# A change to a kernel

A Trainium2 kernel in raw Bass. Each change is traced through the code before it is run; then its result is given, and at the end why.

## The inputs

From the reference program:

~~~python
kernel_name = 'mk_gnn_preln_d1_gnn_r8_0f360e'
_drawn_inputs = setup_inputs
def setup_inputs(seed: int=0):
    np.random.seed(seed)
    _w = jnp.asarray
    def _rec_inputs():
        import jax
        import jax.numpy as jnp
        _gk = jax.random.key(seed)
        x = -0.0009044 + 1 * jax.random.normal(jax.random.fold_in(_gk, 1), (12500, 16), jnp.float32)
        src = jax.random.randint(jax.random.fold_in(_gk, 2), (400000,), 0, 12500, jnp.int32)
        dst = jnp.minimum((12500 * jax.random.uniform(jax.random.fold_in(_gk, 3), (400000,)) ** 2.0).astype(jnp.int32), 99999)
        _o = jnp.argsort(dst, stable=True)
        src = src[_o]
        dst = dst[_o]
        edge_attr_64 = -2.32664e-05 + 0.999985 * jax.random.normal(jax.random.fold_in(_gk, 12), (400000, 64), jnp.float32)
        edge_weight1 = jax.random.uniform(jax.random.fold_in(_gk, 13), (400000, 1), jnp.float32, 0.0, 1)
        return (x, src, dst, edge_attr_64, edge_weight1)
    x, src, dst, edge_attr_64, edge_weight1 = _rec_inputs()
    def _L0_gnn_setup():
        import jax, jax.numpy as jnp
        import numpy as np
        N_NODES = 12500
        N_EDGES = 800000
        H = 16
        RF_DIM = 64
        key = jax.random.key(seed)
        ks = jax.random.split(key, 7)
        feat = jax.random.normal(ks[0], (N_NODES, H), dtype=jnp.float32)
        review_feat = jax.random.normal(ks[1], (N_EDGES, RF_DIM), dtype=jnp.float32)
        edge_w = jax.random.uniform(ks[2], (N_EDGES, 1), dtype=jnp.float32)
        src_idx = jax.random.randint(ks[3], (N_EDGES,), 0, N_NODES, dtype=jnp.int32)
        dst_idx = jax.random.randint(ks[4], (N_EDGES,), 0, N_NODES, dtype=jnp.int32)
        b1 = float(np.sqrt(6.0 / (H + H)))
        W_node = jax.random.uniform(ks[5], (H, H), minval=-b1, maxval=b1, dtype=jnp.float32)
        b2 = float(np.sqrt(6.0 / (H + RF_DIM)))
        W_review = jax.random.uniform(ks[6], (H, RF_DIM), minval=-b2, maxval=b2, dtype=jnp.float32)
        return {'feat': feat, 'review_feat': review_feat, 'edge_w': edge_w, 'src_idx': src_idx, 'dst_idx': dst_idx, 'W_node': W_node, 'W_review': W_review}
    _L0_gnn_all = _L0_gnn_setup()
    _L0_gnn_in = {k: v for k, v in _L0_gnn_all.items() if k in ('W_node', 'W_review')}
    del _L0_gnn_all
    return {'x': x, 'src': src, 'dst': dst, 'edge_attr_64': edge_attr_64, 'edge_weight1': edge_weight1, 'L0_gnn_W_node': _L0_gnn_in['W_node'], 'L0_gnn_W_review': _L0_gnn_in['W_review']}
def setup_inputs(seed=0):
    import zlib
    import numpy as np
    out = dict(_drawn_inputs(seed))
    spreads = {}
    factors = {}
    for name, (base, spread) in spreads.items():
        noise = np.random.default_rng([zlib.crc32(name.encode()), seed]).standard_normal(out[name].shape)
        drawn = base * np.exp(spread * noise) if base else spread * noise
        out[name] = jnp.asarray(drawn.astype(out[name].dtype))
    for name, factor in factors.items():
        out[name] = (out[name] * factor).astype(out[name].dtype)
    return out
~~~

## The kernel

This version passes the check below.

~~~python
from contextlib import ExitStack
import concourse.bass as bass
from concourse import mybir
ALU = mybir.AluOpType
ACT = mybir.ActivationFunctionType
AX = mybir.AxisListType
F32 = mybir.dt.float32
I32 = mybir.dt.int32
P = 128
J = 5
S = 5
T = S * J
GROUP = J * P
CHUNK = S * GROUP
WINDOW = 64
EPS = 1e-5
def bass_gnn_preln(
    nc: bass.Bass,
    x: bass.AP,
    src: bass.AP,
    dst: bass.AP,
    edge_attr: bass.AP,
    edge_weight: bass.AP,
    w_node: bass.AP,
    w_review: bass.AP,
    out: bass.AP,
):
    N, H = x.shape
    E, R = edge_attr.shape
    F = R + H
    C = E // CHUNK
    NP = N // C
    assert E == C * CHUNK and C <= P and N == C * NP and F <= P
    h_table = nc.dram_tensor("h_table", (N, H), F32, kind="Internal").ap()
    base_dram = nc.dram_tensor("base_dram", (2, C * S), F32, kind="Internal").ap()
    BANK = 512
    QUAD = 4
    parts = [(k, min(QUAD, T - k)) for k in range(0, T, QUAD)]
    NB = BANK // H
    out_parts = [(i, min(NB, NP - i)) for i in range(0, NP, NB)]
    with ExitStack() as ctx:
        def sb(name, shape, dt=F32):
            return ctx.enter_context(nc.sbuf_tensor(name, shape, dt))
        def sem(name):
            return ctx.enter_context(nc.semaphore(name))
        x_sb = sb("x_sb", [C, NP, H])
        xc = sb("xc", [C, NP, H])
        sq = sb("sq", [C, NP, H])
        stat = sb("stat", [C, 4, NP])
        ident = sb("ident", [P, P])
        iota_i = sb("iota_i", [P, WINDOW], I32)
        iota = sb("iota", [P, WINDOW])
        w_rows = sb("w_rows", [H, F])
        w_cols = sb("w_cols", [F, H])
        src_i = sb("src_i", [C, CHUNK], I32)
        dst_i = sb("dst_i", [C, CHUNK], I32)
        src_f = sb("src_f", [C, CHUNK])
        dst_f = sb("dst_f", [C, CHUNK])
        wgt_f = sb("wgt_f", [C, CHUNK])
        span = sb("span", [C, 3, S])
        span_row = sb("span_row", [1, 2, C * S])
        reach = sb("reach", [1, 1])
        reach_i = sb("reach_i", [1, 1], I32)
        base_row = sb("base_row", [1, C * S], I32)
        src_t = sb("src_t", [P, C, T], I32)
        rel_t = sb("rel_t", [P, C, T])
        wgt_t = sb("wgt_t", [P, C, T])
        idx = sb("idx", [P, S, J], I32)
        vals = sb("vals", [P, S, J, F])
        sel = sb("sel", [P, S, J, WINDOW])
        acc = sb("acc", [F, N + WINDOW])
        out_sb = sb("out_sb", [C, NP * H])
        banks = [ctx.enter_context(nc.psum_tensor(f"bank{i}", [P, BANK], F32)) for i in range(8)]
        seg = banks[:S]
        turn = banks[S:]
        x_in = sem("x_in")
        src_in = sem("src_in")
        dst_in = sem("dst_in")
        wgt_in = sem("wgt_in")
        w_in = sem("w_in")
        ident_zero = sem("ident_zero")
        ident_done = sem("ident_done")
        iota_made = sem("iota_made")
        chain = sem("chain")
        var_done = sem("var_done")
        std_done = sem("std_done")
        h_done = sem("h_done")
        h_stored = sem("h_stored")
        src_float = sem("src_float")
        rel_done = sem("rel_done")
        span_done = sem("span_done")
        span_out = sem("span_out")
        span_in = sem("span_in")
        reach_done = sem("reach_done")
        turned = sem("turned")
        src_placed = sem("src_placed")
        rel_placed = sem("rel_placed")
        wgt_placed = sem("wgt_placed")
        w_turned = sem("w_turned")
        w_placed = sem("w_placed")
        ea_in = [sem(f"ea_in{s}") for s in range(S)]
        idx_in = [sem(f"idx_in{s}") for s in range(S)]
        h_in = [sem(f"h_in{s}") for s in range(S)]
        sel_in = [sem(f"sel_in{s}") for s in range(S)]
        slot_free = [sem(f"slot_free{s}") for s in range(S)]
        slots_begun = sem("slots_begun")
        acc_step = sem("acc_step")
        shifted = sem("shifted")
        all_added = sem("all_added")
        product = sem("product")
        out_done = sem("out_done")
        out_stored = sem("out_stored")
        block = ctx.enter_context(nc.Block())
        def passes_on(eng):
            eng.wait_ge(reach_done, 1)
            far = eng.value_load(reach_i[0:1, 0:1], min_val=0, max_val=N)
            return far // WINDOW + 1
        @block.sync
        def _(sp):
            sp.dma_start(src_i[:], src.rearrange("(c e) -> c e", c=C)).then_inc(src_in, 16)
            sp.dma_start(x_sb[:], x.rearrange("(p i) f -> p i f", p=C)).then_inc(x_in, 16)
            sp.dma_start(dst_i[:], dst.rearrange("(c e) -> c e", c=C)).then_inc(dst_in, 16)
            sp.dma_start(wgt_f[:], edge_weight.rearrange("(c e) o -> c (e o)", c=C)).then_inc(wgt_in, 16)
            sp.dma_start(w_rows[:, 0:R], w_review).then_inc(w_in, 16)
            sp.dma_start(w_rows[:, R:F], w_node).then_inc(w_in, 16)
            sp.wait_ge(h_done, 1)
            sp.dma_start(h_table.rearrange("(p i) f -> p i f", p=C), xc[:]).then_inc(h_stored, 16)
            sp.wait_ge(span_done, 1)
            sp.dma_start(base_dram.rearrange("k (c s) -> c k s", c=C), span[:, 0:2, :]).then_inc(span_out, 16)
            sp.wait_ge(span_out, 16)
            sp.dma_start(span_row[:], base_dram.rearrange("(o k) g -> o k g", o=1)).then_inc(span_in, 16)
            with sp.Fori(0, passes_on(sp)) as ps:
                with sp.Fori(0, C) as c:
                    turn_no = sp.snap(ps * C + c + 1)
                    for s in range(S):
                        sp.wait_ge(slot_free[s], turn_no)
                        rows = edge_attr[bass.ds(c * CHUNK + s * GROUP, GROUP), :]
                        sp.dma_start(vals[:, s, :, 0:R], rows.rearrange("(p j) f -> p j f", j=J)).then_inc(ea_in[s], 16)
            for n, (i, k) in enumerate(out_parts):
                sp.wait_ge(out_done, n + 1)
                sp.dma_start(out.rearrange("(p i) f -> p (i f)", p=C)[:, i * H:(i + k) * H],
                             out_sb[:, i * H:(i + k) * H]).then_inc(out_stored, 16)
            sp.wait_ge(out_stored, 16 * len(out_parts))
        @block.gpsimd
        def _(pool):
            nc.gpsimd.memset(ident[:], 0.0).then_inc(ident_zero, 1)
            pool.wait_ge(ident_zero, 1)
            nc.gpsimd.affine_select(out=ident[:], in_=ident[:], compare_op=ALU.not_equal, fill=1.0, base=0,
                                    pattern=[[-1, P]], channel_multiplier=1).then_inc(ident_done, 1)
            nc.gpsimd.iota(iota_i[:], pattern=[[1, WINDOW]], base=0, channel_multiplier=0).then_inc(iota_made, 1)
            nc.gpsimd.memset(acc[:], 0.0).then_inc(acc_step, 1)
            loops = passes_on(pool)
            pool.wait_ge(h_stored, 16)
            with pool.Fori(0, loops) as ps:
                with pool.Fori(0, C) as c:
                    turn_no = pool.snap(ps * C + c + 1)
                    for s in range(S):
                        pool.wait_ge(idx_in[s], turn_no)
                        pool.sem_inc(slots_begun, 1)
                        for j in range(J):
                            pool.indirect_dma_start(
                                vals[:, s, j, R:F], None, h_table,
                                bass.IndirectOffsetOnAxis(ap=idx[:, s, j:j + 1], axis=0),
                            ).then_inc(h_in[s], 16)
        @block.scalar
        def _(act):
            act.wait_ge(src_in, 16)
            nc.scalar.copy(src_f[:], src_i[:]).then_inc(src_float, 1)
            act.wait_ge(var_done, 1)
            nc.scalar.activation(stat[:, 2, :], stat[:, 1, :], ACT.Sqrt).then_inc(std_done, 1)
            for n, (k, m) in enumerate(parts):
                act.wait_ge(turned, n + 1)
                nc.scalar.copy(src_t[:, :, k:k + m].rearrange("p c k -> p k c"),
                               turn[n % 3][:, 0:m * C].rearrange("p (k c) -> p k c", c=C)).then_inc(src_placed, 1)
            loops = passes_on(act)
            act.wait_ge(src_placed, len(parts))
            with act.Fori(0, loops) as ps:
                with act.Fori(0, C) as c:
                    turn_no = act.snap(ps * C + c + 1)
                    for s in range(S):
                        act.wait_ge(slot_free[s], turn_no)
                        nc.scalar.copy(idx[:, s, :], src_t[:, bass.ds(c, 1), s * J:(s + 1) * J].rearrange("p o j -> p (o j)")
                                       ).then_inc(idx_in[s], 1)
        @block.vector
        def _(dve):
            steps = [0]
            def link(ins):
                steps[0] += 1
                ins.then_inc(chain, 1)
                dve.wait_ge(chain, steps[0])
            dve.wait_ge(x_in, 16)
            link(nc.vector.tensor_reduce(stat[:, 0, :], x_sb[:], AX.X, ALU.add))
            link(nc.vector.tensor_scalar(stat[:, 1, :], stat[:, 0, :], 1.0 / H, None, ALU.mult))
            link(nc.vector.tensor_tensor(xc[:], x_sb[:], stat[:, 1, :].unsqueeze(2).to_broadcast([C, NP, H]), ALU.subtract))
            link(nc.vector.tensor_tensor(sq[:], xc[:], xc[:], ALU.mult))
            link(nc.vector.tensor_reduce(stat[:, 0, :], sq[:], AX.X, ALU.add))
            nc.vector.tensor_scalar(stat[:, 1, :], stat[:, 0, :], 1.0 / H, EPS, ALU.mult, ALU.add).then_inc(var_done, 1)
            dve.wait_ge(std_done, 1)
            link(nc.vector.reciprocal(stat[:, 3, :], stat[:, 2, :]))
            nc.vector.scalar_tensor_tensor(out=xc[:], in0=xc[:], scalar=0.0,
                                           in1=stat[:, 3, :].unsqueeze(2).to_broadcast([C, NP, H]),
                                           op0=ALU.max, op1=ALU.mult).then_inc(h_done, 1)
            dve.wait_ge(dst_in, 16)
            link(nc.vector.tensor_scalar(dst_f[:], dst_i[:], float(N), None, ALU.min))
            by_group = dst_f[:].rearrange("c (s e) -> c s e", s=S)
            link(nc.vector.tensor_reduce(span[:, 0, :], by_group, AX.X, ALU.min))
            link(nc.vector.tensor_reduce(span[:, 2, :], by_group, AX.X, ALU.max))
            nc.vector.tensor_tensor(span[:, 1, :], span[:, 2, :], span[:, 0, :], ALU.subtract).then_inc(span_done, 1)
            nc.vector.tensor_tensor(by_group, by_group, span[:, 0, :].unsqueeze(2).to_broadcast([C, S, GROUP]),
                                    ALU.subtract).then_inc(rel_done, 1)
            dve.wait_ge(iota_made, 1)
            link(nc.vector.tensor_copy(iota[:], iota_i[:]))
            for a, (placed, dest) in enumerate(((rel_placed, rel_t), (wgt_placed, wgt_t))):
                for i, (k, m) in enumerate(parts):
                    n = (a + 1) * len(parts) + i
                    dve.wait_ge(turned, n + 1)
                    nc.vector.tensor_copy(dest[:, :, k:k + m].rearrange("p c k -> p k c"),
                                          turn[n % 3][:, 0:m * C].rearrange("p (k c) -> p k c", c=C)).then_inc(placed, 1)
            dve.wait_ge(w_turned, 1)
            nc.vector.tensor_copy(w_cols[:], turn[0][0:F, 0:H]).then_inc(w_placed, 1)
            dve.wait_ge(span_in, 16)
            link(nc.vector.tensor_copy(base_row[:], span_row[:, 0, :]))
            link(nc.vector.tensor_reduce(reach[:], span_row[:, 1, :], AX.X, ALU.max))
            nc.vector.tensor_copy(reach_i[:], reach[:]).then_inc(reach_done, 1)
            loops = passes_on(dve)
            dve.wait_ge(rel_placed, len(parts))
            dve.wait_ge(wgt_placed, len(parts))
            with dve.Fori(0, loops) as ps:
                with dve.Fori(0, C) as c:
                    turn_no = dve.snap(ps * C + c + 1)
                    step = dve.snap((ps * C + c) * S + 1)
                    dve.wait_ge(acc_step, step)
                    for s in range(S):
                        dve.wait_ge(slot_free[s], turn_no)
                        for j in range(J):
                            k = s * J + j
                            made = nc.vector.tensor_scalar(sel[:, s, j, :], iota[:],
                                                           rel_t[:, bass.ds(c, 1), k:k + 1].rearrange("p o k -> p (o k)"),
                                                           wgt_t[:, bass.ds(c, 1), k:k + 1].rearrange("p o k -> p (o k)"),
                                                           ALU.is_equal, ALU.mult)
                        made.then_inc(sel_in[s], 1)
                    for s in range(S):
                        base = dve.value_load(base_row[0:1, bass.ds(c * S + s, 1)], min_val=0, max_val=N)
                        dve.wait_ge(slot_free[s], turn_no + 1)
                        dve.wait_ge(acc_step, step + s)
                        window = acc[:, bass.ds(base, WINDOW)]
                        nc.vector.tensor_tensor(window, window, seg[s][0:F, 0:WINDOW], ALU.add).then_inc(acc_step, 1)
                nc.vector.tensor_scalar(rel_t[:], rel_t[:], float(WINDOW), None, ALU.subtract).then_inc(shifted, 1)
                nc.vector.tensor_scalar(base_row[:], base_row[:], float(WINDOW), float(N), ALU.add, ALU.min).then_inc(shifted, 1)
                dve.wait_ge(shifted, ps * 2 + 2)
            dve.wait_ge(acc_step, loops * (C * S) + 1)
            nc.vector.tensor_copy(reach[:], reach_i[:]).then_inc(all_added, 1)
            for n, (i, k) in enumerate(out_parts):
                dve.wait_ge(product, n + 1)
                nc.vector.tensor_tensor(out_sb[:, i * H:(i + k) * H], x_sb[:, i:i + k, :].rearrange("p i f -> p (i f)"),
                                        seg[n][0:C, 0:k * H], ALU.add).then_inc(out_done, 1)
        @block.tensor
        def _(pe):
            pe.wait_ge(ident_done, 1)
            for s in range(S):
                pe.sem_inc(slot_free[s], 1)
            n = 0
            for source, ready, count in ((src_f, src_float, 1), (dst_f, rel_done, 1), (wgt_f, wgt_in, 16)):
                pe.wait_ge(ready, count)
                tiles = source[:].rearrange("c (s p j) -> c s j p", s=S, j=J)
                for k, m in parts:
                    if n >= 3:
                        a, i = divmod(n - 3, len(parts))
                        pe.wait_ge((src_placed, rel_placed, wgt_placed)[a], i + 1)
                    for q in range(m):
                        s, j = divmod(k + q, J)
                        last = nc.tensor.transpose(turn[n % 3][:, q * C:(q + 1) * C], tiles[:, s, j, :], ident[0:C, 0:C])
                    last.then_inc(turned, 1)
                    n += 1
            pe.wait_ge(wgt_placed, len(parts))
            pe.wait_ge(w_in, 32)
            nc.tensor.transpose(turn[0][0:F, 0:H], w_rows[:], ident[0:H, 0:H]).then_inc(w_turned, 1)
            loops = passes_on(pe)
            with pe.Fori(0, loops) as ps:
                with pe.Fori(0, C) as c:
                    turn_no = pe.snap(ps * C + c + 1)
                    for s in range(S):
                        pe.wait_ge(sel_in[s], turn_no)
                        pe.wait_ge(ea_in[s], turn_no * 16)
                        pe.wait_ge(h_in[s], turn_no * (16 * J))
                        for j in range(J):
                            last = nc.tensor.matmul(seg[s][0:F, 0:WINDOW], vals[:, s, j, :], sel[:, s, j, :],
                                                    start=(j == 0), stop=(j == J - 1))
                        last.then_inc(slot_free[s], 1)
            pe.wait_ge(w_placed, 1)
            pe.wait_ge(all_added, 1)
            by_rest = acc[:, 0:N].rearrange("f (p i) -> f i p", i=NP)
            for n, (i, k) in enumerate(out_parts):
                for q in range(k):
                    last = nc.tensor.matmul(seg[n][0:C, q * H:(q + 1) * H], by_rest[:, i + q, :], w_cols[:],
                                            start=True, stop=True)
                last.then_inc(product, 1)
_INS = ["x", "src", "dst", "edge_attr_64", "edge_weight1", "L0_gnn_W_node", "L0_gnn_W_review"]
_OUTS = [((12500, 16), "float32")]
def kernel(**inputs):
    import numpy as _np
    import concourse.bacc as _bacc
    from concourse import mybir as _mybir
    from concourse.bass_utils import run_bass_kernel_spmd as _run
    nc = _bacc.Bacc("TRN2", target_bir_lowering=False, num_devices=1)
    arrays, args = {}, []
    for name in _INS:
        a = _np.ascontiguousarray(inputs[name])
        arrays[f"in_{name}_dram"] = a
        args.append(nc.dram_tensor(f"in_{name}_dram", a.shape, _mybir.dt.from_np(a.dtype), kind="ExternalInput").ap())
    for i, (shape, dtype) in enumerate(_OUTS):
        dt = _mybir.dt.from_np(_np.dtype(dtype))
        args.append(nc.dram_tensor(f"out_{i}_dram", shape, dt, kind="ExternalOutput").ap())
    bass_gnn_preln(nc, *args)
    r = _run(nc, [arrays], core_ids=[0])
    got = tuple(r.results[0][f"out_{i}_dram"] for i in range(len(_OUTS)))
    return got[0]
~~~

## The check

Each version is built for the chip and then run in the instruction-level simulator with its race detector on. The run must end, and the outputs must be finite and agree with the reference within bounds. A version can fail by a data race, a semaphore race, a deadlock, NaN or inf, wrong values, a read of memory that it has not written, or a refusal by the build. The simulator fills memory that was never written with NaN and refuses most reads of bytes that still belong to an earlier tile.

## Change 1, to the kernel above

~~~diff
--- before.py
+++ after.py
@@ -6,6 +6,7 @@
 AX = mybir.AxisListType
 F32 = mybir.dt.float32
 I32 = mybir.dt.int32
+F16 = mybir.dt.float16
 P = 128
 J = 5
 S = 5
@@ -14,6 +15,15 @@
 CHUNK = S * GROUP
 WINDOW = 64
 EPS = 1e-5
+PE_TILES = (2, 3, 3, 2, 0)
+HALVES = ((0, 1), (2, 3))
+ORDER = (0, 1, 2, 4, 3)
+G = sum(PE_TILES)
+FIRST = [sum(PE_TILES[:s]) for s in range(S)]
+NBD = 7
+NA = 14
+DIGIT_B = NA * P
+SCALE = 8192.0
 def bass_gnn_preln(
     nc: bass.Bass,
     x: bass.AP,
@@ -31,11 +41,15 @@
     C = E // CHUNK
     NP = N // C
     assert E == C * CHUNK and C <= P and N == C * NP and F <= P
-    h_table = nc.dram_tensor("h_table", (N, H), F32, kind="Internal").ap()
+    assert N <= NBD * DIGIT_B and DIGIT_B <= 2048 and NBD * H * max(PE_TILES) <= 512
+    NPAD = NBD * DIGIT_B
+    h_table = nc.dram_tensor("h_table", (NPAD, H), F32, kind="Internal").ap()
+    low_dram = nc.dram_tensor("low_dram", (C, G * P), F16, kind="Internal").ap()
     base_dram = nc.dram_tensor("base_dram", (2, C * S), F32, kind="Internal").ap()
     BANK = 512
     QUAD = 4
     parts = [(k, min(QUAD, T - k)) for k in range(0, T, QUAD)]
+    high_parts = [(k, min(QUAD, G - k)) for k in range(0, G, QUAD)]
     NB = BANK // H
     out_parts = [(i, min(NB, NP - i)) for i in range(0, NP, NB)]
     with ExitStack() as ctx:
@@ -45,18 +59,28 @@
             return ctx.enter_context(nc.semaphore(name))
         x_sb = sb("x_sb", [C, NP, H])
         xc = sb("xc", [C, NP, H])
-        sq = sb("sq", [C, NP, H])
+        work = sb("work", [P, NP * H])
+        sq = work[0:C, :].rearrange("p (i f) -> p i f", f=H)
+        h_rows = work[:, 0:NPAD // P * H]
+        out_sb = work[0:C, :]
         stat = sb("stat", [C, 4, NP])
         ident = sb("ident", [P, P])
         iota_i = sb("iota_i", [P, WINDOW], I32)
         iota = sb("iota", [P, WINDOW])
         w_rows = sb("w_rows", [H, F])
         w_cols = sb("w_cols", [F, H])
-        src_i = sb("src_i", [C, CHUNK], I32)
-        dst_i = sb("dst_i", [C, CHUNK], I32)
-        src_f = sb("src_f", [C, CHUNK])
-        dst_f = sb("dst_f", [C, CHUNK])
-        wgt_f = sb("wgt_f", [C, CHUNK])
+        arena = sb("arena", [P, 3 * CHUNK])
+        src_f = arena[0:C, 0:CHUNK]
+        dst_f = arena[0:C, CHUNK:2 * CHUNK]
+        wgt_f = arena[0:C, 2 * CHUNK:3 * CHUNK]
+        src_i = src_f.bitcast(I32)
+        dst_i = dst_f.bitcast(I32)
+        hot = []
+        at = 0
+        for groups in HALVES:
+            n = P * sum(PE_TILES[s] for s in groups)
+            hot.append(arena[:, at:at + NA * n // 2].bitcast(F16).rearrange("p (a n) -> p a n", a=NA))
+            at += NA * n // 2
         span = sb("span", [C, 3, S])
         span_row = sb("span_row", [1, 2, C * S])
         reach = sb("reach", [1, 1])
@@ -67,14 +91,45 @@
         wgt_t = sb("wgt_t", [P, C, T])
         idx = sb("idx", [P, S, J], I32)
         vals = sb("vals", [P, S, J, F])
+        hit = sb("hit", [P, S, J, WINDOW], F16)
         sel = sb("sel", [P, S, J, WINDOW])
+        pe_src = vals[0:C].rearrange("p s j f -> p (s j f)")[:, 0:G * P]
+        pe_cut = sel[0:C].rearrange("p s j w -> p (s j w)")[:, 0:G * P]
+        high = sb("high", [C, G * P])
+        low = sb("low", [C, G * P], F16)
+        low_all = sb("low_all", [P, G * P], F16)
+        high_t = sb("high_t", [P, C, G])
+        own_i = sb("own_i", [P, NA], I32)
+        own = sb("own", [P, NA])
+        digit_i = sb("digit_i", [P, NBD], I32)
+        digit = sb("digit", [P, NBD])
+        table = sb("table", [P, NA, 2, NBD * H], F16)
+        zeros = sb("zeros", [P, H])
+        pick = sb("pick", [P, G, NBD])
+        picked_h = sb("picked_h", [P, 2, max(PE_TILES) * NBD * H])
         acc = sb("acc", [F, N + WINDOW])
-        out_sb = sb("out_sb", [C, NP * H])
         banks = [ctx.enter_context(nc.psum_tensor(f"bank{i}", [P, BANK], F32)) for i in range(8)]
         seg = banks[:S]
         turn = banks[S:]
+        found = banks[S:S + 2]
         x_in = sem("x_in")
         src_in = sem("src_in")
+        zeros_made = sem("zeros_made")
+        zeros_stored = sem("zeros_stored")
+        h_back = sem("h_back")
+        low_done = sem("low_done")
+        high_done = sem("high_done")
+        low_stored = sem("low_stored")
+        high_placed = sem("high_placed")
+        table_done = sem("table_done")
+        src_read = sem("src_read")
+        low_in = [sem("low_in_a"), sem("low_in_b")]
+        hot_in = [sem("hot_in_a"), sem("hot_in_b")]
+        found_in = [sem(f"found_in{s}") for s in range(S)]
+        masked = [sem(f"masked{s}") for s in range(S)]
+        pick_in = sem("pick_in")
+        picked = [sem(f"picked{s}") for s in range(S)]
+        hit_in = [sem(f"hit_in{s}") for s in range(S)]
         dst_in = sem("dst_in")
         wgt_in = sem("wgt_in")
         w_in = sem("w_in")
@@ -111,31 +166,53 @@
         out_done = sem("out_done")
         out_stored = sem("out_stored")
         block = ctx.enter_context(nc.Block())
+        def columns(half):
+            start = FIRST[HALVES[half][0]]
+            return slice(P * start, P * (start + sum(PE_TILES[s] for s in HALVES[half])))
         def passes_on(eng):
             eng.wait_ge(reach_done, 1)
             far = eng.value_load(reach_i[0:1, 0:1], min_val=0, max_val=N)
             return far // WINDOW + 1
         @block.sync
         def _(sp):
-            sp.dma_start(src_i[:], src.rearrange("(c e) -> c e", c=C)).then_inc(src_in, 16)
+            sp.dma_start(src_i, src.rearrange("(c e) -> c e", c=C)).then_inc(src_in, 16)
             sp.dma_start(x_sb[:], x.rearrange("(p i) f -> p i f", p=C)).then_inc(x_in, 16)
-            sp.dma_start(dst_i[:], dst.rearrange("(c e) -> c e", c=C)).then_inc(dst_in, 16)
-            sp.dma_start(wgt_f[:], edge_weight.rearrange("(c e) o -> c (e o)", c=C)).then_inc(wgt_in, 16)
+            sp.dma_start(dst_i, dst.rearrange("(c e) -> c e", c=C)).then_inc(dst_in, 16)
+            sp.dma_start(wgt_f, edge_weight.rearrange("(c e) o -> c (e o)", c=C)).then_inc(wgt_in, 16)
             sp.dma_start(w_rows[:, 0:R], w_review).then_inc(w_in, 16)
             sp.dma_start(w_rows[:, R:F], w_node).then_inc(w_in, 16)
             sp.wait_ge(h_done, 1)
-            sp.dma_start(h_table.rearrange("(p i) f -> p i f", p=C), xc[:]).then_inc(h_stored, 16)
+            sp.dma_start(h_table[0:N, :].rearrange("(p i) f -> p i f", p=C), xc[:]).then_inc(h_stored, 16)
+            sp.wait_ge(zeros_made, 1)
+            sp.dma_start(h_table[N:NPAD, :], zeros[0:NPAD - N, :]).then_inc(zeros_stored, 16)
+            sp.wait_ge(h_stored, 16)
+            sp.wait_ge(zeros_stored, 16)
+            sp.dma_start(h_rows.rearrange("p (k f) -> p k f", f=H),
+                         h_table.rearrange("(k p) f -> p k f", p=P)).then_inc(h_back, 16)
             sp.wait_ge(span_done, 1)
             sp.dma_start(base_dram.rearrange("k (c s) -> c k s", c=C), span[:, 0:2, :]).then_inc(span_out, 16)
             sp.wait_ge(span_out, 16)
             sp.dma_start(span_row[:], base_dram.rearrange("(o k) g -> o k g", o=1)).then_inc(span_in, 16)
+            sp.wait_ge(low_done, 1)
+            sp.dma_start(low_dram, low[:]).then_inc(low_stored, 16)
+            sp.wait_ge(low_stored, 16)
+            def load_low(half, chunk):
+                cols = columns(half)
+                sp.dma_start(low_all[:, cols], low_dram[bass.ds(chunk, 1), cols].to_broadcast([P, cols.stop - cols.start])
+                             ).then_inc(low_in[half], 16)
+            load_low(0, 0)
+            load_low(1, 0)
             with sp.Fori(0, passes_on(sp)) as ps:
                 with sp.Fori(0, C) as c:
                     turn_no = sp.snap(ps * C + c + 1)
-                    for s in range(S):
+                    for s in ORDER:
                         sp.wait_ge(slot_free[s], turn_no)
                         rows = edge_attr[bass.ds(c * CHUNK + s * GROUP, GROUP), :]
                         sp.dma_start(vals[:, s, :, 0:R], rows.rearrange("(p j) f -> p j f", j=J)).then_inc(ea_in[s], 16)
+                    next_chunk = sp.snap((c + 1) % C)
+                    for half in range(2):
+                        sp.wait_ge(hot_in[half], turn_no)
+                        load_low(half, next_chunk)
             for n, (i, k) in enumerate(out_parts):
                 sp.wait_ge(out_done, n + 1)
                 sp.dma_start(out.rearrange("(p i) f -> p (i f)", p=C)[:, i * H:(i + k) * H],
@@ -148,16 +225,19 @@
             nc.gpsimd.affine_select(out=ident[:], in_=ident[:], compare_op=ALU.not_equal, fill=1.0, base=0,
                                     pattern=[[-1, P]], channel_multiplier=1).then_inc(ident_done, 1)
             nc.gpsimd.iota(iota_i[:], pattern=[[1, WINDOW]], base=0, channel_multiplier=0).then_inc(iota_made, 1)
+            nc.gpsimd.iota(own_i[:], pattern=[[P, NA]], base=0, channel_multiplier=1).then_inc(iota_made, 1)
+            nc.gpsimd.iota(digit_i[:], pattern=[[DIGIT_B, NBD]], base=0, channel_multiplier=0).then_inc(iota_made, 1)
+            nc.gpsimd.memset(zeros[:], 0.0).then_inc(zeros_made, 1)
             nc.gpsimd.memset(acc[:], 0.0).then_inc(acc_step, 1)
             loops = passes_on(pool)
             pool.wait_ge(h_stored, 16)
             with pool.Fori(0, loops) as ps:
                 with pool.Fori(0, C) as c:
                     turn_no = pool.snap(ps * C + c + 1)
-                    for s in range(S):
+                    for s in ORDER:
                         pool.wait_ge(idx_in[s], turn_no)
                         pool.sem_inc(slots_begun, 1)
-                        for j in range(J):
+                        for j in range(J - PE_TILES[s]):
                             pool.indirect_dma_start(
                                 vals[:, s, j, R:F], None, h_table,
                                 bass.IndirectOffsetOnAxis(ap=idx[:, s, j:j + 1], axis=0),
@@ -165,7 +245,7 @@
         @block.scalar
         def _(act):
             act.wait_ge(src_in, 16)
-            nc.scalar.copy(src_f[:], src_i[:]).then_inc(src_float, 1)
+            nc.scalar.copy(src_f, src_i).then_inc(src_float, 1)
             act.wait_ge(var_done, 1)
             nc.scalar.activation(stat[:, 2, :], stat[:, 1, :], ACT.Sqrt).then_inc(std_done, 1)
             for n, (k, m) in enumerate(parts):
@@ -174,13 +254,21 @@
                                turn[n % 3][:, 0:m * C].rearrange("p (k c) -> p k c", c=C)).then_inc(src_placed, 1)
             loops = passes_on(act)
             act.wait_ge(src_placed, len(parts))
+            act.wait_ge(wgt_placed, len(parts))
             with act.Fori(0, loops) as ps:
                 with act.Fori(0, C) as c:
                     turn_no = act.snap(ps * C + c + 1)
-                    for s in range(S):
+                    for s in ORDER:
                         act.wait_ge(slot_free[s], turn_no)
                         nc.scalar.copy(idx[:, s, :], src_t[:, bass.ds(c, 1), s * J:(s + 1) * J].rearrange("p o j -> p (o j)")
                                        ).then_inc(idx_in[s], 1)
+                    for s in ORDER:
+                        act.wait_ge(hit_in[s], turn_no)
+                        for j in range(J):
+                            k = s * J + j
+                            made = nc.scalar.activation(sel[:, s, j, :], hit[:, s, j, :], ACT.Copy,
+                                                        scale=wgt_t[:, bass.ds(c, 1), k:k + 1].rearrange("p o k -> p (o k)"))
+                        made.then_inc(sel_in[s], 1)
         @block.vector
         def _(dve):
             steps = [0]
@@ -201,8 +289,8 @@
                                            in1=stat[:, 3, :].unsqueeze(2).to_broadcast([C, NP, H]),
                                            op0=ALU.max, op1=ALU.mult).then_inc(h_done, 1)
             dve.wait_ge(dst_in, 16)
-            link(nc.vector.tensor_scalar(dst_f[:], dst_i[:], float(N), None, ALU.min))
-            by_group = dst_f[:].rearrange("c (s e) -> c s e", s=S)
+            link(nc.vector.tensor_scalar(dst_f, dst_i, float(N), None, ALU.min))
+            by_group = dst_f.rearrange("c (s e) -> c s e", s=S)
             link(nc.vector.tensor_reduce(span[:, 0, :], by_group, AX.X, ALU.min))
             link(nc.vector.tensor_reduce(span[:, 2, :], by_group, AX.X, ALU.max))
             nc.vector.tensor_tensor(span[:, 1, :], span[:, 2, :], span[:, 0, :], ALU.subtract).then_inc(span_done, 1)
@@ -210,12 +298,46 @@
                                     ALU.subtract).then_inc(rel_done, 1)
             dve.wait_ge(iota_made, 1)
             link(nc.vector.tensor_copy(iota[:], iota_i[:]))
+            dve.wait_ge(src_float, 1)
+            tiles = src_f.rearrange("c (s p j) -> c s j p", s=S, j=J)
+            for s in range(S):
+                if PE_TILES[s]:
+                    last = nc.vector.tensor_copy(
+                        pe_src[:, FIRST[s] * P:(FIRST[s] + PE_TILES[s]) * P].rearrange("c (g p) -> c g p", p=P),
+                        tiles[:, s, J - PE_TILES[s]:J, :])
+            last.then_inc(src_read, 1)
+            dve.wait_ge(src_read, 1)
+            rest = pe_src
+            for bit in (4, 2, 1):
+                link(nc.vector.tensor_scalar(pe_cut, rest, float(bit * DIGIT_B), float(-bit * DIGIT_B), ALU.is_ge, ALU.mult))
+                link(nc.vector.tensor_tensor(high[:], rest, pe_cut, ALU.add))
+                rest = high[:]
+            nc.vector.tensor_copy(low[:], high[:]).then_inc(low_done, 1)
+            nc.vector.tensor_tensor(high[:], pe_src, high[:], ALU.subtract).then_inc(high_done, 1)
+            dve.wait_ge(iota_made, 3)
+            link(nc.vector.tensor_copy(own[:], own_i[:]))
+            link(nc.vector.tensor_copy(digit[:], digit_i[:]))
+            dve.wait_ge(h_back, 16)
+            by_digit = h_rows.rearrange("p (b a f) -> p a b f", b=NBD, a=NA)
+            parts_of = [table[:, :, i, :].rearrange("p a (b f) -> p a b f", f=H) for i in range(2)]
+            for a in range(NA):
+                last = nc.vector.tensor_scalar(parts_of[0][:, a], by_digit[:, a], SCALE, None, ALU.mult)
+            link(last)
+            for a in range(NA):
+                last = nc.vector.scalar_tensor_tensor(out=parts_of[1][:, a], in0=by_digit[:, a], scalar=SCALE,
+                                                      in1=parts_of[0][:, a], op0=ALU.mult, op1=ALU.subtract)
+            last.then_inc(table_done, 1)
             for a, (placed, dest) in enumerate(((rel_placed, rel_t), (wgt_placed, wgt_t))):
                 for i, (k, m) in enumerate(parts):
                     n = (a + 1) * len(parts) + i
                     dve.wait_ge(turned, n + 1)
                     nc.vector.tensor_copy(dest[:, :, k:k + m].rearrange("p c k -> p k c"),
                                           turn[n % 3][:, 0:m * C].rearrange("p (k c) -> p k c", c=C)).then_inc(placed, 1)
+            for i, (k, m) in enumerate(high_parts):
+                n = 3 * len(parts) + i
+                dve.wait_ge(turned, n + 1)
+                nc.vector.tensor_copy(high_t[:, :, k:k + m].rearrange("p c k -> p k c"),
+                                      turn[n % 3][:, 0:m * C].rearrange("p (k c) -> p k c", c=C)).then_inc(high_placed, 1)
             dve.wait_ge(w_turned, 1)
             nc.vector.tensor_copy(w_cols[:], turn[0][0:F, 0:H]).then_inc(w_placed, 1)
             dve.wait_ge(span_in, 16)
@@ -225,26 +347,63 @@
             loops = passes_on(dve)
             dve.wait_ge(rel_placed, len(parts))
             dve.wait_ge(wgt_placed, len(parts))
+            dve.wait_ge(high_placed, len(high_parts))
+            def make_hot(half):
+                for a in range(NA):
+                    made = nc.vector.tensor_scalar(hot[half][:, a, :], low_all[:, columns(half)], own[:, a:a + 1],
+                                                   None, ALU.is_equal)
+                made.then_inc(hot_in[half], 1)
+            dve.wait_ge(turned, 3 * len(parts) + len(high_parts))
+            dve.wait_ge(low_in[0], 16)
+            make_hot(0)
             with dve.Fori(0, loops) as ps:
                 with dve.Fori(0, C) as c:
                     turn_no = dve.snap(ps * C + c + 1)
                     step = dve.snap((ps * C + c) * S + 1)
                     dve.wait_ge(acc_step, step)
-                    for s in range(S):
+                    nc.vector.tensor_tensor(pick[:], high_t[:, bass.ds(c, 1), :].rearrange("p o g -> p (o g)").unsqueeze(2).to_broadcast([P, G, NBD]),
+                                            digit[:].unsqueeze(1).to_broadcast([P, G, NBD]), ALU.is_equal).then_inc(pick_in, 1)
+                    for s in ORDER:
                         dve.wait_ge(slot_free[s], turn_no)
-                        for j in range(J):
-                            k = s * J + j
-                            made = nc.vector.tensor_scalar(sel[:, s, j, :], iota[:],
-                                                           rel_t[:, bass.ds(c, 1), k:k + 1].rearrange("p o k -> p (o k)"),
-                                                           wgt_t[:, bass.ds(c, 1), k:k + 1].rearrange("p o k -> p (o k)"),
-                                                           ALU.is_equal, ALU.mult)
-                        made.then_inc(sel_in[s], 1)
-                    for s in range(S):
+                        nc.vector.tensor_tensor(hit[:, s], iota[:].unsqueeze(1).to_broadcast([P, J, WINDOW]),
+                                                rel_t[:, bass.ds(c, 1), s * J:(s + 1) * J].rearrange("p o j -> p (o j)").unsqueeze(2).to_broadcast([P, J, WINDOW]),
+                                                ALU.is_equal).then_inc(hit_in[s], 1)
+                    def choose(s):
+                        m = PE_TILES[s]
+                        dve.wait_ge(found_in[s], turn_no)
+                        dve.wait_ge(pick_in, turn_no)
+                        if s >= 2:
+                            dve.wait_ge(picked[s - 2], turn_no)
+                        nc.vector.scalar_tensor_tensor(
+                            out=picked_h[:, s % 2, 0:m * NBD * H].rearrange("p (g b f) -> p g b f", g=m, b=NBD),
+                            in0=found[s % 2][:, 0:m * NBD * H].rearrange("p (g b f) -> p g b f", g=m, b=NBD),
+                            scalar=1.0 / SCALE,
+                            in1=pick[:, FIRST[s]:FIRST[s] + m, :].unsqueeze(3).to_broadcast([P, m, NBD, H]),
+                            op0=ALU.mult, op1=ALU.mult).then_inc(masked[s], 1)
+                        dve.wait_ge(masked[s], turn_no)
+                        nc.vector.tensor_reduce(vals[:, s, J - m:J, R:F],
+                                                picked_h[:, s % 2, 0:m * NBD * H].rearrange("p (g b f) -> p g f b", g=m, b=NBD),
+                                                AX.X, ALU.add).then_inc(picked[s], 1)
+                    def add_up(n):
+                        s = ORDER[n]
                         base = dve.value_load(base_row[0:1, bass.ds(c * S + s, 1)], min_val=0, max_val=N)
                         dve.wait_ge(slot_free[s], turn_no + 1)
-                        dve.wait_ge(acc_step, step + s)
+                        dve.wait_ge(acc_step, step + n)
                         window = acc[:, bass.ds(base, WINDOW)]
                         nc.vector.tensor_tensor(window, window, seg[s][0:F, 0:WINDOW], ALU.add).then_inc(acc_step, 1)
+                    dve.wait_ge(low_in[1], turn_no * 16)
+                    make_hot(1)
+                    choose(0)
+                    choose(1)
+                    add_up(0)
+                    dve.wait_ge(low_in[0], turn_no * 16 + 16)
+                    make_hot(0)
+                    choose(2)
+                    add_up(1)
+                    choose(3)
+                    add_up(2)
+                    add_up(3)
+                    add_up(4)
                 nc.vector.tensor_scalar(rel_t[:], rel_t[:], float(WINDOW), None, ALU.subtract).then_inc(shifted, 1)
                 nc.vector.tensor_scalar(base_row[:], base_row[:], float(WINDOW), float(N), ALU.add, ALU.min).then_inc(shifted, 1)
                 dve.wait_ge(shifted, ps * 2 + 2)
@@ -260,34 +419,60 @@
             for s in range(S):
                 pe.sem_inc(slot_free[s], 1)
             n = 0
-            for source, ready, count in ((src_f, src_float, 1), (dst_f, rel_done, 1), (wgt_f, wgt_in, 16)):
+            by_tile = [a.rearrange("c (s p j) -> c s j p", s=S, j=J) for a in (src_f, dst_f, wgt_f)]
+            by_tile = [[a[:, k // J, k % J, :] for k in range(T)] for a in by_tile]
+            by_tile.append([high[:, g * P:(g + 1) * P] for g in range(G)])
+            for tiles, ready, count in zip(by_tile, (src_float, rel_done, wgt_in, high_done), (1, 1, 16, 1)):
                 pe.wait_ge(ready, count)
-                tiles = source[:].rearrange("c (s p j) -> c s j p", s=S, j=J)
-                for k, m in parts:
+                for k, m in (parts if len(tiles) == T else high_parts):
                     if n >= 3:
                         a, i = divmod(n - 3, len(parts))
                         pe.wait_ge((src_placed, rel_placed, wgt_placed)[a], i + 1)
                     for q in range(m):
-                        s, j = divmod(k + q, J)
-                        last = nc.tensor.transpose(turn[n % 3][:, q * C:(q + 1) * C], tiles[:, s, j, :], ident[0:C, 0:C])
+                        last = nc.tensor.transpose(turn[n % 3][:, q * C:(q + 1) * C], tiles[k + q], ident[0:C, 0:C])
                     last.then_inc(turned, 1)
                     n += 1
-            pe.wait_ge(wgt_placed, len(parts))
+            pe.wait_ge(high_placed, len(high_parts))
             pe.wait_ge(w_in, 32)
             nc.tensor.transpose(turn[0][0:F, 0:H], w_rows[:], ident[0:H, 0:H]).then_inc(w_turned, 1)
             loops = passes_on(pe)
+            pe.wait_ge(table_done, 1)
+            pe.wait_ge(w_placed, 1)
             with pe.Fori(0, loops) as ps:
                 with pe.Fori(0, C) as c:
                     turn_no = pe.snap(ps * C + c + 1)
-                    for s in range(S):
+                    def look_up(s):
+                        half = s // 2
+                        if s == HALVES[half][0]:
+                            pe.wait_ge(hot_in[half], turn_no)
+                        for a in range(NA):
+                            for g in range(PE_TILES[s]):
+                                at = (FIRST[s] + g) * P - columns(half).start
+                                for part in range(2):
+                                    last = nc.tensor.matmul(found[s % 2][:, g * NBD * H:(g + 1) * NBD * H],
+                                                            hot[half][:, a, at:at + P], table[:, a, part, :],
+                                                            start=(a == 0 and g == 0 and part == 0),
+                                                            stop=(a == NA - 1 and part == 1), skip_group_check=True)
+                        last.then_inc(found_in[s], 1)
+                    def sum_up(s):
                         pe.wait_ge(sel_in[s], turn_no)
                         pe.wait_ge(ea_in[s], turn_no * 16)
-                        pe.wait_ge(h_in[s], turn_no * (16 * J))
+                        pe.wait_ge(h_in[s], turn_no * (16 * (J - PE_TILES[s])))
+                        if PE_TILES[s]:
+                            pe.wait_ge(picked[s], turn_no)
                         for j in range(J):
                             last = nc.tensor.matmul(seg[s][0:F, 0:WINDOW], vals[:, s, j, :], sel[:, s, j, :],
                                                     start=(j == 0), stop=(j == J - 1))
                         last.then_inc(slot_free[s], 1)
-            pe.wait_ge(w_placed, 1)
+                    look_up(0)
+                    look_up(1)
+                    sum_up(0)
+                    look_up(2)
+                    sum_up(1)
+                    look_up(3)
+                    sum_up(2)
+                    sum_up(4)
+                    sum_up(3)
             pe.wait_ge(all_added, 1)
             by_rest = acc[:, 0:N].rearrange("f (p i) -> f i p", i=NP)
             for n, (i, k) in enumerate(out_parts):
~~~

### Trace

1. Hunks. Sizes: E=400000, CHUNK=3200, C=125, NP=100, F=80, G=10, FIRST=[0,2,5,7+1=8,10], DIGIT_B=1792, NPAD=12544.
- Constants; `h_table` padded, `low_dram` new, `high_parts` = (0,4),(4,4),(8,2).
- `work` holds `sq`, `h_rows`, `out_sb`.
- `arena` holds `src_f/src_i`, `dst_f/dst_i`, `wgt_f` and both `hot` halves.
- `pe_src` aliases `vals`, `pe_cut` aliases `sel`; new tiles; `found` = banks 5, 6 = `turn[0]`, `turn[1]`; new semaphores.
- SP: zero pad, `h_rows` reload, `low_dram` store, `load_low` per half.
- Pool: two iotas, `zeros`, fewer gathers.
- ACT: in-place copy, `sel` made from `hit`.
- DVE: digit split, `table`, `high_t`, `make_hot`, `choose`, `add_up`.
- PE: fourth transpose set, `look_up`, `sum_up`, `w_placed` wait moved up.

2. Space per partition, bytes. x_sb, xc, work 19200; stat 1600; ident 512; iotas 512; w 384; arena 38400; span 60; span_row 5000; reach 8; base_row 2500; src_t, rel_t, wgt_t 37500; idx 100; vals 8000; hit 3200; sel 6400; high 5120; low 2560; low_all 2560; high_t 5000; own and digit 168; table 6272; zeros 64; pick 280; picked_h 2688; acc 50256. Sum 198344 B, about 194 KiB. The Trainium skill, "SBUF — State Buffer", gives about 208 KiB usable, so it fits. `hot`: each half n=640, 4480 words, 8960 ≤ 9600. `pe_src` 1280 ≤ 2000; `pe_cut` 1280 ≤ 1600; `h_rows` 1568 ≤ 1600.

3. `work` alias. Does the `h_rows` load overwrite `sq` early? It follows `h_done`, which comes after the linked reduce of `sq`. `out_sb` is written after the loop, and PE waited `table_done`, which follows the last read of `h_rows`. Both orders hold. The pad is rows 12500..12543, 44 rows of `zeros`, and the reload waits `h_stored` and `zeros_stored`.

4. `iota_made` now has three producers. `dve.wait_ge(iota_made, 1)` precedes the copy of `iota_i`. Can another iota meet it? All three increments come from Pool instructions; `iota_i` is issued first, and each Q7 core is FIFO, so completion of any later one implies each core has finished the first. The wait for 3 covers `own_i` and `digit_i`.

5. `arena` reuse. `make_hot(0)` writes words 0..4479 after `turned` ≥ 21+3 = 24, so all transposes of the three sources are done. DVE's read of `src_f` was closed by `src_read`; `rel_done` was waited by PE before its transposes. The aliases are dead by then.

6. `pe_src`/`pe_cut` against first writers of `vals` and `sel`. SP loads `vals` after `passes_on`, that is `reach_done`. The last reader of `pe_src` increments `high_done`; PE waits it, transposes, increments `w_turned`, which DVE waits before `reach_done`. The chain covers it, and `pe_cut` too.

7. Digit split tail: `tensor_copy(low[:], high[:]).then_inc(low_done, 1)` reads `high`; the next DVE instruction writes `high` with no wait. This is a same-engine write-after-read. The Trainium skill, "VectorE: DVE Perf Modes", warns of read-after-write between consecutive ops and states that the next op does not start until the pipe has emptied; reads of the earlier op are then past. The risk is left with the detector's model. Both ops read the linked `high`. Values: the remainder is below 1792, exact in fp16; src < 12500 gives digit ≤ 6.

8. Transposes n=21..23: waits `wgt_placed` for n−3 = 18..20, `divmod(.,7)` = (2,4..6), counts 5..7, the last users of the same bank. The `w_rows` transpose waits `high_placed` 3, and DVE issued those copies after the `wgt_t` copies. PE enters the loop after `w_placed`, so `found[0]` is free; `found[1]` (n=22) is covered by `high_placed`.

9. Deadlock in the loop, turn 1. DVE: pick, hit ×5 (`slot_free` = 1), `make_hot(1)`, `choose(0)` needs `look_up(0)` (`hot_in[0]` = 1, made before the loop), `choose(1)`, `add_up(0)` needs `sum_up(0)`, which needs `picked[0]`, `sel_in`, `ea_in`, `h_in`. Then `low_in[0]` ≥ 32: SP issues it after `hot_in[0]` ≥ 1 and its five `slot_free` waits. `choose(2)`, `choose(3)` are met by `look_up(2)`, `look_up(3)`, which need only `hot_in[1]`. No cycle.

10. `hot` write-after-read. `make_hot(0)` for turn t+1 follows `found_in[0]`, `found_in[1]` ≥ t, which end PE's reads of `hot[0]`. `make_hot(1)` at t+1 follows `found_in[2]`, `found_in[3]` of turn t. `low_all` reloads wait `hot_in[half]` ≥ t; `low_in` has one DMA in flight per half.

11. Semaphore ambiguity on `hot_in[0]`: PE waits value t at `look_up(0)`; increment t+1 follows `found_in[1]`, after that wait. SP waits value t before issuing the load that `make_hot(0)` needs. `hot_in[1]` is the same. Each wait has one possible increment.

12. PSUM `found` reuse. `look_up(2)` writes bank 5; it follows `sum_up(0)`, which waited `picked[0]`, after `masked[0]`, the read of bank 5. `look_up(3)` writes bank 6 after `sum_up(1)` and `picked[1]`. Next turn `look_up(0)` and `look_up(1)` follow `sum_up(2)` and `sum_up(3)`, with `picked[2]`, `picked[3]`. Banks are never shared live.

13. Accumulation bits. `start` only on the first matmul in the bank; groups g use disjoint columns of 112, at most 336 ≤ 512. The Trainium skill, "PSUM — Partial Sum Buffer", names this idiom as working: later groups find cleared bits and overwrite.

14. `picked_h`, `pick`, `hit`, `sel`, `vals`. `choose(0)` at t+1 rewrites slot 0, read by `choose(2)`'s reduce of turn t; `add_up` waited `slot_free[2]` ≥ t+1, which follows `picked[2]`. Slot 1 likewise through `slot_free[3]`. `pick` rewrite follows all `masked` waits. `hit[s]` rewrite waits `slot_free[s]`, after `sel_in[s]`. ACT writes `sel[s]` after `hit_in[s]`. The reduce into `vals[:, s, J-m:J, R:F]` is disjoint from the gathers (j < J−m) and from columns 0:R. `h_in` counts: 48, 32, 32, 48, 80 per turn match.

15. `seg[s]` and `rel_t`. `sum_up(s)` at t+1 needs `sel_in`, hence `hit_in`, issued after `acc_step` ≥ step, so all adds are done. The `rel_t` shift follows `hit` through `sel_in` and `slot_free`.

16. End of the run. On the last turn SP issues `load_low(1, next_chunk)`, whose `low_in[1]` increment no one waits for. It touches only `low_all` and `low_dram`, which nothing uses afterwards, so no conflicting access exists; whether an unwaited DMA is refused the Trainium skill does not say.

17. Values. Edge p of tile (s,j) has low in column g·128+p and high in `high_t[p,c,g]`. `hot[q,a,e]` = (low == 128a+q). Row k·128+q with k = b·14+a is node 1792b+128a+q, matching `by_digit`. h ≤ √15 ≈ 3.9, times 8192 ≈ 31700 < 65504, so no inf. The two-part fp16 split keeps about 22 bits. Operand legality: fp16 × fp16 matmul into fp32 PSUM, one PSUM input per DVE op, 4-D patterns, `% C` in a snap; nothing printed forbids these.

18. Weighing. No certain fault was found. Possible ones are a detector report on the `low`/`high` write-after-read, the trailing unwaited load, or a builder refusal of an operand. The riskiest new access is the `found` bank rewrite, closed by `pe.wait_ge(picked[s], turn_no)`. The forecast is a pass.

Verdict before the run: it passes the check (chance of passing: 66 in 100).

### Result

The version failed with a semaphore race.

~~~text
SemaphoreRace: The program ends on core 0 but no engine of the core is ordered after these semaphore increments. Wait for each on core 0 before the program ends (a plain Pool drain also waits for Pool's own DMAs):
  semaphore $112 low_in_b: SP (I-155) (incremented it to 2016)
~~~

## Trying a fix

Step 16 found this fault. `$112 low_in_b` is `low_in[1]`, and 2016 is 16 · 126: the load before the loop plus 125 turns of one pass. DVE's waits stop at 2000. The end needs a wait for `loops * (C * 16) + 16`, beside DVE's final `acc_step` wait.

~~~diff
--- before.py
+++ after.py
@@ -409,4 +409,5 @@
                 dve.wait_ge(shifted, ps * 2 + 2)
             dve.wait_ge(acc_step, loops * (C * S) + 1)
+            dve.wait_ge(low_in[1], loops * (C * 16) + 16)
             nc.vector.tensor_copy(reach[:], reach_i[:]).then_inc(all_added, 1)
             for n, (i, k) in enumerate(out_parts):
~~~

With one pass the new wait asks for exactly 2016, the total that SP posts. SP issues the last load after `hot_in[1]`, which DVE has already incremented, so no cycle arises. `low_in[0]` already reaches 2016 through the wait inside the last turn. The count scales with `loops` as the `acc_step` wait does. What remains is the risk that wrong values were hidden behind the message. Chance of passing: 91 in 100.

The patched version passed the check.

The run confirms that the added wait removes the refusal and that no wrong values lay behind it; the patched version was not run on a chip. The wait cures the fault. It adds an order that the rule does not ask for: the copy behind `all_added`, and with it the output phase, now also waits for a load that nothing reads. SP could instead wait after its last `out_stored` wait, with `loops` named there; that placement was not run.

## Why change 1 failed

A program may not end while a DMA's semaphore increment has no engine ordered after it; this rule comes from the message. In the kernel before the change every DMA semaphore was awaited to its final value, for example `ea_in[s]` at `turn_no * 16`.

The Trainium skill, "DMA: Bandwidth & Descriptors", states that only the full increment shows that a DMA's data has landed, so without a final wait nothing kept the last write into `low_all` inside the program.

The trace in hindsight. Step 16 found the exact load and its unawaited increment, but did not count them as a fault: "It touches only `low_all` and `low_dram`, which nothing uses afterwards, so no conflicting access exists". It tested for a data race and left open whether an unawaited increment is refused. Step 18 listed the load as merely possible, although it is left unawaited on every schedule.

Step 9 says that `look_up(2)` and `look_up(3)` "need only `hot_in[1]`". PE's program also puts them behind `sum_up(0)` and `sum_up(1)`, and so behind the waits of those two. DVE issues what those waits need from it before `choose(2)` and `choose(3)`, so the conclusion that there is no cycle holds.

The `low`/`high` write-after-read of step 7 stands unchanged in the patched version, which settles it for the simulator only. The reason that step 7 gave is incomplete: the page it cites adds that a next op that is not held starts earlier, and both ops here start at partition 0, which does not hold the second.

To carry over. When a change prefetches the next turn's data inside a loop, compare each DMA semaphore's final value with the largest wait on it; a last prefetch that no engine is ordered after before the program ends fails the check as a semaphore race even if its data is never read. The rule in the message holds for any DMA's semaphore increment, not only for a prefetch's, and a plain Pool drain also waits for Pool's own DMAs.
